# Graph layer: normalised node gather, edge messages, segment sums, two dense layers

A Trainium2 kernel in raw Bass, and a series of changes to it. Each change is traced through the code, then its result is given.

The kernel normalises 6272 padded nodes, stores their rows to `h_table`, and walks 124 chunks of 1664 edges as 31 turns of four slots. A chunk's 13 source tiles come from gathers on the GPSIMD queue, from four one-hot matmul tiles on the tensor engine, and, for the chunks in `ROW_CHUNKS`, from one tile that the sync queue fetches row by row into column 0 of `gath_wide`. The scalar engine copies edge data into `edge_near` and turns keys into one-hot form in `keyhot` for every chunk after the first; the vector engine picks candidates from `ps_cand`, adds edges and rows, and splits the result into segment ends. The tensor engine scatters the ends, the vector engine adds them into `agg`, and two dense layers follow part by part. Counting semaphores order everything; `summed` starts at 4, `cands_ready` at 8 and `act_hots` at 1.

## The inputs

The reference program's inputs, by name, type and shape:

~~~text
x: float32 [6250, 64]
src: int32 [206250]
dst: int32 [206250]
edge_attr_64: float32 [206250, 64]
L0_gnn_W1: float32 [64, 64]
L0_gnn_b1: float32 [64]
L0_gnn_W2: float32 [64, 64]
L0_gnn_b2: float32 [64]
~~~

## The kernel

This version passes the check below. Parts that the changes do not touch are left out, as marked.

~~~python
from contextlib import ExitStack
import numpy as np
import concourse.bass as bass
from concourse import mybir
from concourse.alu_op_type import AluOpType as ALU
ACT = mybir.ActivationFunctionType
F32 = mybir.dt.float32
I32 = mybir.dt.int32
AX_X = mybir.AxisListType.X
P = 128
D = 64
EPS = 1e-5
N_NODES = 6250
N_EDGES = 206250
NODES_PER_PART = -(-N_NODES // P)
NODES_PAD = NODES_PER_PART * P
GROUP = 7
N_GROUPS = NODES_PER_PART // GROUP
assert N_GROUPS * GROUP == NODES_PER_PART
TILES_PER_CHUNK = 13
CHUNK = TILES_PER_CHUNK * P
N_CHUNKS = -(-N_EDGES // CHUNK)
EDGES_PAD = N_CHUNKS * CHUNK
SLOTS = 4
PAIR = 2
PAIRS = SLOTS // PAIR
TURNS = N_CHUNKS // SLOTS
assert TURNS * SLOTS == N_CHUNKS
MARGIN = 8
WIN = 64
AGG_COLS = MARGIN + NODES_PAD + WIN
BLOCK = 64
ENDS = 2
SEGMENT_STEPS = 3
N_BLOCKS = NODES_PAD // BLOCK
BANK = 512
TURN_ROWS = (4, GROUP - 4)
TURNS_BESIDE = ((0, 1, 2, 3), (4, 5), (6,), ())
FIRST_HALF = 4
NEAR_CHUNKS, FAR_CHUNKS = slice(0, 3 * SLOTS), slice(3 * SLOTS, N_CHUNKS)
PART = 192
FIRST_PART_TURN = 2
LOOP_PARTS = TURNS - FIRST_PART_TURN
LOOP_NODES = LOOP_PARTS * PART
LAST_NODES = 6048
END_PARTS = ((LOOP_NODES, LAST_NODES), (LAST_NODES, NODES_PAD))
END_COLS = NODES_PAD - LOOP_NODES
PENULT, LAST = LOOP_PARTS, LOOP_PARTS + 1
N_PARTS = LOOP_PARTS + len(END_PARTS)
LAST_CHUNK = -(-LAST_NODES * N_EDGES // (N_NODES * CHUNK)) + 1
assert LOOP_NODES < LAST_NODES and N_CHUNKS - SLOTS < LAST_CHUNK < N_CHUNKS
WEIGHT_LOADS = 6
PE_TILES = (4, 4, 4, 4)
PE_FIRST = (4, 4, 4, 4)
PE_MAX = max(PE_TILES)
PE_TURN = sum(PE_TILES)
CHUNKS_FREE = 2
CANDS_FREE = CHUNKS_FREE * PE_TILES[0]
assert PE_FIRST[-1] == PE_TILES[-1] and PE_MAX >= max(PE_FIRST)
CAND = GROUP
ROW_SLOTS = (3, 1)
ROWS_AT = (16, 6)
ROWS_A_LOAD = 16
ROW_TILES = (TURNS - 1) * PAIRS * sum(ROWS_AT) // P
ROW_CHUNKS = [((-(-P * (k + 1) // sum(ROWS_AT)) - 1) // PAIRS + 1, ROW_SLOTS[k % 2]) for k in range(ROW_TILES)]
KEY_BLOCKS = N_GROUPS
KEYS_BEHIND = 1
POOL_LOW = 3
WARM_ROWS = (P, P - 1, P // 2)
FIRST_NEAR = 1
NEAR_GROUPS = sum(len(g) for g in TURNS_BESIDE[:FIRST_NEAR + 1])
CAND_BANKS = 4
F16 = mybir.dt.float16
BF16 = mybir.dt.bfloat16
SCALE = 2048.0
assert D ** 0.5 * SCALE < 65504
ROUND = 1.5 * 2.0 ** 23
def pe_tiles(t, u):
    return PE_FIRST[u] if t == 0 else PE_TILES[u]
def row_tiles(t, u):
    return int((t, u) in ROW_CHUNKS)
def pool_tiles(t, u):
    return TILES_PER_CHUNK - pe_tiles(t, u) - row_tiles(t, u)
def pe_before(t, u, i=0):
    return sum(pe_tiles(c // SLOTS, c % SLOTS) for c in range(t * SLOTS + u)) + i
def pool_through(t, u):
    return sum(pool_tiles(k, u) for k in range(t + 1))
def rows_through(t, u):
    return P * (ROW_CHUNKS.index((t, u)) // 2 + 1)
def cand_bank(t, u, i):
    return pe_before(t, u, i) % CAND_BANKS
def bank_uses_before(t, u, i):
    before = pe_before(t, u, i)
    return before - CAND_BANKS + 1 if before >= CAND_BANKS else None
def row_share(t, h, edges):
    begin = ((t - 1) * PAIRS + h) * sum(ROWS_AT) + (ROWS_AT[0] if edges else 0)
    return range(begin, min(begin + ROWS_AT[edges], P * ROW_TILES))
def build(nc, x_rows, x_t, src_t, src_rows, src_keys, src_cands, dst_t, base_t, edges_t, w1, b1, w2, b2, out):
    h_table = nc.dram_tensor("h_table", [NODES_PAD, D], F32, kind="Internal").ap()
    h_store = h_table.rearrange("(a p b) d -> p a (b d)", a=N_GROUPS, p=P)
    key_table = nc.dram_tensor("key_table", [P, P * PE_MAX], F16, kind="Internal").ap()
    with ExitStack() as ctx:
        def sb(name, shape, dt=F32):
            return ctx.enter_context(nc.sbuf_tensor(name, shape, dt))
        def sem(name):
            return ctx.enter_context(nc.semaphore(name))
        xh = sb("xh", [P, 2 * NODES_PER_PART, D])
        x_a = xh[:, 0:NODES_PER_PART, :]
        h_a = xh[:, NODES_PER_PART:, :]
# ... lines 110 to 140 left out
        offset = sb("offset", [P, N_CHUNKS, ENDS])
        place = sb("place", [P, N_CHUNKS, ENDS])
        place_max = sb("place_max", [P, 1])
        place_min = sb("place_min", [P, 1])
        side_min = sb("side_min", [P, 1])
        low = sb("low", [P, 1])
        apart = sb("apart", [P, 1])
        outside = sb("outside", [P, 1])
        outside_i = sb("outside_i", [1, 1], I32)
        idx_all = sb("idx_all", [P, N_CHUNKS, TILES_PER_CHUNK], I32)
        idx_again = sb("idx_again", [P, TILES_PER_CHUNK], I32)
        edge_pair = [sb(f"edge_pair{h}", [P, PAIR, TILES_PER_CHUNK, D]) for h in range(PAIRS)]
        edge = [edge_pair[u // PAIR][:, u % PAIR, :, :] for u in range(SLOTS)]
        gath_wide = [sb(f"gath{u}", [P, TILES_PER_CHUNK + (u in ROW_SLOTS), D]) for u in range(SLOTS)]
        gath = [gath_wide[u][:, 0:TILES_PER_CHUNK, :] for u in range(SLOTS)]
        row_idx = sb("row_idx", [len(ROW_CHUNKS), P], I32)
        parts = sb("parts", [P, ENDS, D, TILES_PER_CHUNK])
        msg = parts[:, 0, :, :].rearrange("p d r -> p (d r)").rearrange("p (r d) -> p r d", d=D)
        ends = [sb(f"ends{u}", [P, ENDS, D]) for u in range(SLOTS)]
        onehot = [sb(f"onehot{u}", [P, ENDS, WIN]) for u in range(SLOTS)]
        src_k = sb("src_k", [P, P * PE_MAX], I32)
        key_h = sb("key_h", [P, P * PE_MAX], F16)
        row_pick = sb("row_pick", [P, PAIR, P], F16)
        src_c = sb("src_c", [P, N_CHUNKS, PE_MAX], I32)
        warm = sb("warm", [P, len(WARM_ROWS), D])
        cand_mask = sb("cand_mask", [P, N_CHUNKS * PE_MAX, CAND])
        key_iota_i = sb("key_iota_i", [P, KEY_BLOCKS], I32)
        key_iota = sb("key_iota", [P, KEY_BLOCKS])
        key_bias = sb("key_bias", [P, KEY_BLOCKS])
        hot_bias = sb("hot_bias", [P, 1])
        table_hi = sb("table_hi", [P, KEY_BLOCKS, D, CAND], F16)
        table_lo = sb("table_lo", [P, KEY_BLOCKS, D, CAND], F16)
        key_pair = [sb(f"key_pair{h}", [P, PAIR, P * PE_MAX], F16) for h in range(PAIRS)]
        key = [key_pair[u // PAIR][:, u % PAIR, :] for u in range(SLOTS)]
        keyhot = [sb(f"keyhot{i}", [P, KEY_BLOCKS, P * PE_MAX], F16) for i in range(2)]
# ... lines 176 to 192 left out
        ps_edge = ctx.enter_context(nc.psum_tensor("ps_edge", [P, 2 * BANK], F32))
        ps = [ctx.enter_context(nc.psum_tensor(f"ps{i}", [P, BANK], F32)) for i in range(2)] + \
            [ps_edge[:, i * BANK:(i + 1) * BANK] for i in range(2)]
        edge_near = ps_edge[:, 0:TILES_PER_CHUNK * D].rearrange("p (r d) -> p r d", d=D)
        ps_cand = [ctx.enter_context(nc.psum_tensor(f"ps_cand{i}", [P, BANK], F32)) for i in range(CAND_BANKS)]
# ... lines 198 to 216 left out
        h_ready = sem("h_ready")
        h_stored = sem("h_stored")
        turned = sem("turned")
        turned_copied = sem("turned_copied")
# ... lines 221 to 227 left out
        masks_made = sem("masks_made")
        keys_spread = sem("keys_spread")
        table_hi_made = sem("table_hi_made")
        table_made = sem("table_made")
        key_loaded = [sem(f"key_loaded{h}") for h in range(PAIRS)]
        keyhot_ready = sem("keyhot_ready")
        cands_ready = sem("cands_ready")
        masked = sem("masked")
        selected = sem("selected")
        first_idx_loaded = sem("first_idx_loaded")
        late_idx_loaded = sem("late_idx_loaded")
        row_idx_loaded = sem("row_idx_loaded")
        rows_landed = [sem(f"rows_landed{s}") for s in ROW_SLOTS]
        edge_loaded = [sem(f"edge_loaded{h}") for h in range(PAIRS)]
        gathered = [sem(f"gathered{u}") for u in range(SLOTS)]
        slot_taken = sem("slot_taken")
        summed = sem("summed")
        edge_copied = sem("edge_copied")
        parted = sem("parted")
        ends_ready = sem("ends_ready")
        key_bias_made = sem("key_bias_made")
        key_distances = sem("key_distances")
        act_hots = sem("act_hots")
        scattered = sem("scattered")
        accumulated = sem("accumulated")
        warmed = sem("warmed")
        g_free = sem("g_free")
        g_idx_loaded = sem("g_idx_loaded")
# ... lines 256 to 264 left out
        layer1_done = sem("layer1_done")
        z1_ready = sem("z1_ready")
        layer2_done = sem("layer2_done")
        out_ready = sem("out_ready")
        out_stored = sem("out_stored")
        again_loaded = sem("again_loaded")
        again_layer1 = sem("again_layer1")
        again_z1 = sem("again_z1")
        again_layer2 = sem("again_layer2")
        again_out = sem("again_out")
        again_stored = sem("again_stored")
        def slot_rows(t, u):
            shift = int(u in ROW_SLOTS and not row_tiles(t, u))
            return gath_wide[u][:, shift:shift + TILES_PER_CHUNK, :]
        def gather_rows(rows, idx, tiles, signal, released=None):
            for r in range(tiles):
                if released is not None and r in released:
                    nc.gpsimd.wait_ge(cands_ready, released[r])
                nc.gpsimd.indirect_dma_start(
                    out=rows[:, r, :], out_offset=None, in_=h_table,
                    in_offset=bass.IndirectOffsetOnAxis(ap=idx[:, r:r + 1], axis=0),
                ).then_inc(signal, 16)
        def first(t):
            return isinstance(t, int) and t == 0
        def back(t, u, n):
            turns = (n - u + SLOTS - 1) // SLOTS
            return t - turns, u - n + turns * SLOTS
        def near(t, u):
            return u > 0 or not first(t)
        def iota_grid(n):
            return iota_f[:, 0:n].unsqueeze(1).to_broadcast([P, TILES_PER_CHUNK, n])
        def alone(t, u):
            return isinstance(t, int) and (t, u) == (TURNS - 1, SLOTS - 1)
        def scatter_window(t, u):
            return ps[1][:, 0:WIN] if alone(t, u) else ps[0][:, u % PAIR * WIN:(u % PAIR + 1) * WIN]
        def scatter_ends(u, bank, signal):
            for k in range(ENDS):
                last = nc.tensor.matmul(bank[k * D:(k + 1) * D, :], ends[u][:, k, :], onehot[u][:, k, :],
                                        start=True, stop=True)
            last.then_inc(signal, 1)
        def scatter_strays(bank, signal):
            for r in range(TILES_PER_CHUNK):
                half = slice(r % 2 * D, r % 2 * D + D)
                last = nc.tensor.matmul(bank[half, 0:BLOCK], msg[:, r, :], stray_hot[:, r, :], start=(r < 2),
                                        stop=(r >= TILES_PER_CHUNK - 2))
            last.then_inc(signal, 1)
        def turn_bank(g, k):
            return g % 2 * len(TURN_ROWS) + k
        def centre(engine, g):
            return engine.tensor_tensor(x_a[:, group_rows(g), :], x_a[:, group_rows(g), :],
                                        row_mean[:, group_rows(g)].unsqueeze(2).to_broadcast([P, GROUP, D]),
                                        ALU.subtract)
        def group_rows(g):
            return slice(g * GROUP, (g + 1) * GROUP)
        def first_layer(nodes, n, out, done):
            nc.tensor.matmul(out, w1_sb[:, :], agg[:, bass.ds(nodes + MARGIN, n)], start=True,
                             stop=True).then_inc(done, 1)
        def first_relu(out, bank, ready):
            nc.scalar.activation(out, bank, ACT.Relu, bias=b1_sb[:, 0:1]).then_inc(ready, 1)
        def second_layer(z1, out, done):
            nc.tensor.matmul(out, w2_sb[:, :], z1, start=True, stop=True).then_inc(done, 1)
        def add_residual(out, x, bank, ready):
            nc.vector.scalar_tensor_tensor(out=out, in0=bank, scalar=b2_sb[:, 0:1], in1=x, op0=ALU.add,
                                           op1=ALU.add).then_inc(ready, 1)
        part_bank = [ps[1][0:D, k * PART:(k + 1) * PART] for k in range(2)]
        def end_cols(part):
            start, stop = END_PARTS[part - LOOP_PARTS]
            return slice(start - LOOP_NODES, stop - LOOP_NODES)
        def end_bank(part, layer):
            start, stop = END_PARTS[part - LOOP_PARTS]
            return ps_cand[2 * (part - LOOP_PARTS) + layer][0:D, 0:stop - start]
        def first_end_layer(part, done):
            first_layer(END_PARTS[part - LOOP_PARTS][0], END_PARTS[part - LOOP_PARTS][1] - END_PARTS[part - LOOP_PARTS][0],
                        end_bank(part, 0), done)
        block = ctx.enter_context(nc.Block())
        @block.sync
        def _(sp):
            for g in range(1, N_GROUPS, 2):
                sp.dma_start(x_a[:, group_rows(g), :], x_rows[:, g, :, :]).then_inc(x_loaded[g], 16)
            sp.dma_start(src_k[:, :], src_keys).then_inc(keys_loaded, 16)
            sp.dma_start(idx_all[:, 0:SLOTS, :], src_t[:, 0:SLOTS, :]).then_inc(first_idx_loaded, 16)
            for h in range(PAIRS):
                sp.dma_start(edge_pair[h][:, :, :, :], edges_t[:, h * PAIR:(h + 1) * PAIR, :, :]
                             ).then_inc(edge_loaded[h], 16)
            for g in range(N_GROUPS):
                sp.wait_ge(h_ready, g + 1)
                sp.dma_start(h_store[:, g, :], h_a[:, group_rows(g), :].rearrange("p b d -> p (b d)")
                             ).then_inc(h_stored, 16)
            sp.wait_ge(keys_made, 1)
            sp.dma_start(key_table, key_h[:, :]).then_inc(keys_stored, 16)
            sp.wait_ge(keys_stored, 16)
            for h in range(1, PAIRS):
                sp.dma_start(key_pair[h][:, :, :].rearrange("p c e -> p (c e)"),
                             key_table[h * PAIR:(h + 1) * PAIR].rearrange("c e -> (c e)").partition_broadcast(P)
                             ).then_inc(key_loaded[h], 16)
            def fetch_rows(rows):
                while len(rows):
                    k, p = rows.start // P, rows.start % P
                    n = min(ROWS_A_LOAD, len(rows), P - p)
                    _, nodes = nc.values_load_multi_w_load_instructions(
                        row_idx[k:k + 1, p:p + n], engines=(mybir.EngineType.SP,), min_val=0, max_val=NODES_PAD - 1,
                        skip_runtime_bounds_check_because="the sources are node numbers")
                    for i, node in enumerate(nodes):
                        sp.dma_start(gath_wide[ROW_CHUNKS[k][1]][p + i:p + i + 1, 0, :], h_table[bass.ds(node, 1), :]
                                     ).then_inc(rows_landed[k % 2], 16)
                    rows = rows[n:]
            def load_pair(t, h):
                rows = bass.ds(t * SLOTS + h * PAIR, PAIR)
                end = (h + 1) * PAIR
                if (t, h) == (1, 0):
                    sp.wait_ge(keyhot_ready, 1)
                sp.wait_ge(act_hots, t * SLOTS + (end - SLOTS))
                sp.dma_start(key_pair[h][:, :, :].rearrange("p c e -> p (c e)"),
                             key_table[rows].rearrange("c e -> (c e)").partition_broadcast(P)
                             ).then_inc(key_loaded[h], 16)
                fetch_rows(row_share(t, h, False))
                sp.wait_ge(summed, t * SLOTS + end)
                sp.dma_start(edge_pair[h][:, :, :, :], edges_t[:, rows, :, :]).then_inc(edge_loaded[h], 16)
                if h == 0 or t <= FIRST_PART_TURN:
                    fetch_rows(row_share(t, h, True))
            sp.dma_start(idx_all[:, SLOTS:, :], src_t[:, SLOTS:, :]).then_inc(late_idx_loaded, 16)
            sp.dma_start(row_idx[:, :], src_rows).then_inc(row_idx_loaded, 16)
            sp.dma_start(b1_sb[:, :], b1).then_inc(weights_loaded, 16)
            for half in range(2):
                sp.dma_start(w1_sb[half * D:(half + 1) * D, :], w1).then_inc(weights_loaded, 16)
            sp.dma_start(w2_sb[:, :], w2).then_inc(weights_loaded, 16)
            sp.dma_start(b2_sb[:, :], b2).then_inc(weights_loaded, 16)
            sp.dma_start(end_x[:, :], x_t[:, LOOP_NODES:]).then_inc(weights_loaded, 16)
            sp.wait_ge(row_idx_loaded, 16)
            sp.wait_ge(h_stored, 16 * N_GROUPS)
            for t in range(1, FIRST_PART_TURN + 1):
                for h in range(PAIRS):
                    load_pair(t, h)
            sp.dma_start(part_x[:, :], x_t[:, 0:PART]).then_inc(part_loaded, 16)
            for t in range(FIRST_PART_TURN + 1, TURNS):
                for h in range(PAIRS):
                    load_pair(t, h)
                sp.wait_ge(out_ready, t - FIRST_PART_TURN)
                sp.dma_start(out[:, bass.ds(t * PART - (FIRST_PART_TURN + 1) * PART, PART)], part_out[:, :]
                             ).then_inc(out_stored, 16)
                fetch_rows(row_share(t, PAIRS - 1, True))
                sp.wait_ge(out_stored, t * 16 - 16 * FIRST_PART_TURN)
                sp.dma_start(part_x[:, :], x_t[:, bass.ds(t * PART - FIRST_PART_TURN * PART, PART)]
                             ).then_inc(part_loaded, 16)
            def store_end(part, ready, count, stored):
                sp.wait_ge(ready, count)
                sp.dma_start(out[:, END_PARTS[part - LOOP_PARTS][0]:END_PARTS[part - LOOP_PARTS][1]],
                             end_out[:, end_cols(part)]).then_inc(stored, 16)
            sp.wait_ge(out_ready, LOOP_PARTS)
            sp.dma_start(out[:, LOOP_NODES - PART:LOOP_NODES], part_out[:, :]).then_inc(out_stored, 16)
            store_end(PENULT, out_ready, PENULT + 1, out_stored)
            sp.wait_ge(flag_ready, 1)
            flag = sp.value_load(outside_i[0:1, 0:1], min_val=0, max_val=P)
            with sp.If(flag > 0):
                with sp.Fori(0, N_CHUNKS) as c:
                    sp.wait_ge(g_free, c + 1)
                    sp.dma_start(idx_again[:, :].rearrange("p (c r) -> p c r", c=1), src_t[:, bass.ds(c, 1), :]
                                 ).then_inc(g_idx_loaded, 16)
                    sp.dma_start(edge_pair[0][:, 0:1, :, :], edges_t[:, bass.ds(c, 1), :, :]).then_inc(g_edge_loaded, 16)
                sp.wait_ge(out_stored, 16 * LAST)
                with sp.Fori(0, LOOP_PARTS) as k:
                    sp.dma_start(part_x[:, :], x_t[:, bass.ds(k * PART, PART)]).then_inc(again_loaded, 16)
                    sp.wait_ge(again_out, k + 1)
                    sp.sem_inc(store_begun, 1)
                    sp.dma_start(out[:, bass.ds(k * PART, PART)], part_out[:, :]).then_inc(again_stored, 16)
                    sp.wait_ge(again_stored, k * 16 + 16)
                    sp.sem_inc(store_begun, 1)
# ... lines 432 to 436 left out
        def _(pool):
# ... lines 438 to 461 left out
            pool.wait_ge(first_idx_loaded, 16)
            pool.wait_ge(h_stored, 16 * N_GROUPS)
            def gather_chunk(t, u):
                if (t, u) == (1, 0):
                    pool.wait_ge(late_idx_loaded, 16)
                pool.wait_ge(summed, t * SLOTS + (u + 1))
                n, m, k = pool_tiles(t, u), pe_tiles(t, u), row_tiles(t, u)
                gather_rows(slot_rows(t, u)[:, k:, :], idx_all[:, t * SLOTS + u, k:], n, gathered[u],
                            {i * n // m: pe_before(t, u, i) + 1 for i in range(m)})
            pool.sem_inc(summed, SLOTS)
            pool.sem_inc(cands_ready, CANDS_FREE)
            for t in range(TURNS):
                for u in range(SLOTS):
                    gather_chunk(t, u)
            pool.wait_ge(warmed, 16 * len(WARM_ROWS))
            pool.wait_ge(flag_ready, 1)
            flag = pool.value_load(outside_i[0:1, 0:1], min_val=0, max_val=P)
# ... lines 479 to 485 left out
        def _(act):
# ... lines 487 to 493 left out
            def mean(g):
                act.wait_ge(dve_sums, g + 1)
                nc.scalar.activation(row_mean[:, group_rows(g)], row_sum[:, group_rows(g)], ACT.Copy,
                                     scale=1.0 / D).then_inc(mean_ready, 1)
            def square(g):
                act.wait_ge(centred, g + 1)
                nc.scalar.activation(x_sq[:, group_rows(g), :], x_a[:, group_rows(g), :], ACT.Square
                                     ).then_inc(squared, 1)
            def deviation(groups):
                j = slice(groups[0] * GROUP, (groups[-1] + 1) * GROUP)
                act.wait_ge(summed_sq, groups[-1] + 1)
                nc.scalar.activation(row_std[:, j], row_ssq[:, j], ACT.Sqrt, bias=eps_col[:, 0:1],
                                     scale=1.0 / D).then_inc(std_ready, 1)
# ... lines 507 to 514 left out
            def spread_keys():
                for u in range(PAIR):
                    act.wait_ge(keys_spread, u + 1)
                    nc.scalar.activation(key[u], ps_cand[CAND_BANKS - 1 - u][:, 0:P * PE_MAX], ACT.Copy
                                         ).then_inc(key_loaded[0], 16 // PAIR)
# ... lines 520 to 525 left out
            def zero_odd_half():
                act.wait_ge(ident_made, 1)
                nc.scalar.activation(agg[D:2 * D, :], iota_f[D:2 * D, 0:1].to_broadcast([D, AGG_COLS]), ACT.Copy,
                                     scale=0.0).then_inc(odd_half_zeroed, 1)
            agg_rows = agg[0:D, MARGIN:MARGIN + NODES_PAD].rearrange("d (a p b) -> d a b p", a=N_GROUPS, b=GROUP)
            def copy_turned(g):
                for k, n in enumerate(TURN_ROWS):
                    b = sum(TURN_ROWS[:k])
                    act.wait_ge(turned, g * len(TURN_ROWS) + k + 1)
                    nc.scalar.activation(agg_rows[:, g, b:b + n, :],
                                         ps[turn_bank(g, k)][0:D, 0:n * P].rearrange("d (b p) -> d b p", p=P),
                                         ACT.Copy).then_inc(turned_copied, 1)
            def copy_edges(t, u):
                if u % PAIR == 0 or first(t):
                    act.wait_ge(edge_loaded[u // PAIR], t * 16 + 16)
                nc.scalar.activation(edge_near, edge[u], ACT.Copy).then_inc(edge_copied, 1)
            def key_differences(t, u):
                n = pe_tiles(t, u) * P
                if u % PAIR == 0 or first(t):
                    act.wait_ge(key_loaded[u // PAIR], t * 16 + 16)
                if u >= 2 or not first(t):
                    act.wait_ge(cands_ready, pe_before(*back(t, u, 1)) + CANDS_FREE)
                for a in range(KEY_BLOCKS):
                    last = nc.scalar.activation(keyhot[u % 2][:, a, 0:n], key[u][:, P * PE_MAX - n:], ACT.Abs,
                                                bias=key_bias[:, a:a + 1])
                last.then_inc(key_distances, 1)
            def key_hots(t, u):
                n = pe_tiles(t, u) * P
                act.wait_ge(key_distances, t * SLOTS + u)
                nc.scalar.activation(keyhot[u % 2][:, :, 0:n], keyhot[u % 2][:, :, 0:n], ACT.Relu,
                                     bias=hot_bias[:, 0:1], scale=-1.0 / SCALE).then_inc(act_hots, 1)
            def compare_keys(t, u):
                key_differences(t, u)
                key_hots(t, u)
            def copy_next(t, u):
                act.wait_ge(parted, t * SLOTS + u)
                copy_edges(t, u)
            act.sem_inc(act_hots, 1)
            act.wait_ge(key_bias_made, 1)
            for u in range(SLOTS - 1):
                compare_keys(0, u + 1)
                for g in TURNS_BESIDE[u]:
                    copy_turned(g)
                if u == FIRST_NEAR:
                    act.wait_ge(turned_copied, NEAR_GROUPS * len(TURN_ROWS))
                    copy_edges(0, 1)
            copy_next(0, 2)
            zero_odd_half()
            compare_keys(1, 0)
            for u in range(1, SLOTS):
                copy_next(*back(1, u, 2))
                compare_keys(1, u)
            act.wait_ge(weights_loaded, 16 * WEIGHT_LOADS)
            for t in range(FIRST_PART_TURN, TURNS):
                for u in range(SLOTS):
                    if u == SLOTS - 1:
                        act.wait_ge(layer1_done, t - (FIRST_PART_TURN - 1))
                        first_relu(part_z1[:, :], part_bank[0], z1_ready)
                    copy_next(*back(t, u, 2))
                    compare_keys(t, u)
            copy_next(TURNS - 1, SLOTS - 2)
            copy_next(TURNS - 1, SLOTS - 1)
            act.wait_ge(layer1_done, PENULT + 1)
            first_relu(end_z1[:, end_cols(PENULT)], end_bank(PENULT, 0), z1_ready)
            act.wait_ge(flag_ready, 1)
            flag = act.value_load(outside_i[0:1, 0:1], min_val=0, max_val=P)
            with act.If(flag > 0):
                with act.Fori(0, N_CHUNKS) as c:
                    act.wait_ge(g_summed, c + 1)
                    nc.scalar.activation(msg, edge_sum, ACT.Relu).then_inc(g_msg, 1)
                with act.Fori(0, LOOP_PARTS) as k:
                    act.wait_ge(again_layer1, k + 1)
# ... lines 598 to 603 left out
        def _(dve):
            steps = [0]
            def then(ins):
                steps[0] += 1
                ins.then_inc(dve_step, 1)
                dve.wait_ge(dve_step, steps[0])
# ... lines 610 to 623 left out
            def quotient(out, steps_of, n):
                then(nc.vector.tensor_scalar(steps_of[0], n, 1.0 / CAND, -(CAND // 2) / CAND, ALU.mult, ALU.add))
                then(nc.vector.tensor_scalar(steps_of[1], steps_of[0], ROUND, None, ALU.add))
                return nc.vector.tensor_scalar(out, steps_of[1], -ROUND, None, ALU.add)
            def compare_first_keys():
                dve.wait_ge(key_loaded[0], 16)
                for a in range(KEY_BLOCKS):
                    last = nc.vector.tensor_scalar(keyhot[0][:, a, :], key[0], key_iota[:, a:a + 1], 1.0 / SCALE,
                                                   ALU.is_equal, ALU.mult)
                last.then_inc(keyhot_ready, 1)
# ... lines 634 to 637 left out
            def square_sums(g):
                dve.wait_ge(squared, g + 1)
                nc.vector.tensor_reduce(row_ssq[:, group_rows(g)], x_sq[:, group_rows(g), :], AX_X,
                                        ALU.add).then_inc(summed_sq, 1)
            def inverse(half, groups):
                j = slice(groups[0] * GROUP, (groups[-1] + 1) * GROUP)
                dve.wait_ge(std_ready, half + 1)
                then(nc.vector.reciprocal(row_rstd[:, j], row_std[:, j]))
            def scaled(g):
                nc.vector.scalar_tensor_tensor(
                    out=h_a[:, group_rows(g), :], in0=x_a[:, group_rows(g), :], scalar=0.0,
                    in1=row_rstd[:, group_rows(g)].unsqueeze(2).to_broadcast([P, GROUP, D]),
                    op0=ALU.max, op1=ALU.mult).then_inc(h_ready, 1)
# ... lines 651 to 669 left out
            def candidate_masks(t):
                n = SLOTS * PE_MAX
                return nc.vector.tensor_tensor(cand_mask[:, bass.ds(t * n, n), :],
                                               cand[:, bass.ds(t * SLOTS, SLOTS), :].rearrange("p c r -> p (c r)").unsqueeze(2)
                                               .to_broadcast([P, n, CAND]),
                                               iota_f[:, 0:CAND].unsqueeze(1).to_broadcast([P, n, CAND]),
                                               ALU.is_equal).then_inc(masks_made, 1)
            def candidate_numbers():
                then(nc.vector.tensor_copy(src_cf[:, :, :], src_c[:, :, :]))
                then(quotient(quot_c0[:, :, :], (quot_c0[:, :, :], quot_c1[:, :, :]), src_cf[:, :, :]))
                then(nc.vector.scalar_tensor_tensor(out=cand[:, :, :], in0=quot_c0[:, :, :], scalar=-float(CAND),
                                                    in1=src_cf[:, :, :], op0=ALU.mult, op1=ALU.add))
            def sides(chunks, k):
                r = k * (TILES_PER_CHUNK - 1)
                then(nc.vector.tensor_tensor(side[:, chunks, k, :], dst_i[:, chunks, :], dst_i[:, chunks, r:r + 1]
                                             .to_broadcast([P, chunks.stop - chunks.start, TILES_PER_CHUNK]),
                                             ALU.is_equal))
            def window_places(chunks):
                then(nc.vector.tensor_tensor(offset[:, chunks, :], dst_i[:, chunks, 0:TILES_PER_CHUNK:TILES_PER_CHUNK - 1],
                                             base_i[:, chunks].unsqueeze(2)
                                             .to_broadcast([P, chunks.stop - chunks.start, ENDS]), ALU.subtract))
                nc.vector.tensor_copy(place[:, chunks, 0], offset[:, chunks, 0])
                then(nc.vector.scalar_tensor_tensor(out=place[:, chunks, 1], in0=side[:, chunks, 0, TILES_PER_CHUNK - 1],
                                                    scalar=0.5, in1=offset[:, chunks, 1], op0=ALU.mult, op1=ALU.add))
            def covered_edges():
                then(nc.vector.tensor_tensor(stray[:, :, :], side[:, :, 0, :], side[:, :, 1, :], ALU.max))
            def least_covered():
                then(nc.vector.tensor_reduce(side_min[:, :], stray[:, :, :], mybir.AxisListType.XY, ALU.min))
# ... lines 698 to 716 left out
            def combine(t, u, between=None, ready=None):
# ... lines 718 to 722 left out
                for i in range(pe_tiles(t, u)):
                    buf = cand_bank(t, u, i)
                    mask = cand_mask[:, bass.ds(c * PE_MAX + (PE_MAX - pe_tiles(t, u) + i), 1), :]
                    dve.wait_ge(cands_ready, pe_before(t, u, i) + (1 + CANDS_FREE))
                    nc.vector.tensor_tensor(picked[i][:, :, :],
                                            ps_cand[buf][:, 0:D * CAND].rearrange("p (d b) -> p d b", b=CAND),
                                            mask.to_broadcast([P, D, CAND]), ALU.mult).then_inc(masked, 1)
                    if ready is not None:
                        segment_step(i, *ready)
                    dve.wait_ge(masked, pe_before(t, u, i) + 1)
                    nc.vector.tensor_reduce(slot_rows(t, u)[:, TILES_PER_CHUNK - pe_tiles(t, u) + i, :], picked[i][:, :, :], AX_X,
                                            ALU.add).then_inc(selected, 1)
                if between is not None:
                    dve.wait_ge(layer2_done, between - (FIRST_PART_TURN - 1))
                    dve.wait_ge(part_loaded, between * 16 - 16 * (FIRST_PART_TURN - 1))
                    add_residual(part_out[:, :], part_x[:, :], part_bank[1], out_ready)
                if ready is not None:
                    for step in range(pe_tiles(t, u), SEGMENT_STEPS):
                        segment_step(step, *ready)
                if u % 2 and not first(t):
                    dve.wait_ge(scattered, c - SLOTS + 1)
                nc.vector.tensor_tensor(onehot[u][:, :, :], iota_f[:, 0:WIN].unsqueeze(1).to_broadcast([P, ENDS, WIN]),
                                        place[:, bass.ds(c, 1), :].rearrange("p c k -> p (c k)").unsqueeze(2)
                                        .to_broadcast([P, ENDS, WIN]),
                                        ALU.is_equal)
            def sum_edges(t, u):
                if near(t, u):
                    dve.wait_ge(edge_copied, t * SLOTS + u)
                else:
                    dve.wait_ge(edge_loaded[u // PAIR], t * 16 + 16)
                dve.wait_ge(gathered[u], 16 * pool_through(t, u))
                if row_tiles(t, u):
                    dve.wait_ge(rows_landed[ROW_SLOTS.index(u)], 16 * rows_through(t, u))
                if alone(t, u):
                    dve.wait_ge(selected, pe_before(t, u, pe_tiles(t, u)))
                nc.vector.tensor_tensor(edge_near if near(t, u) else edge_sum, slot_rows(t, u),
                                        edge_near if near(t, u) else edge[u], ALU.add).then_inc(summed, 1)
            def part_edges(t, u):
                dve.wait_ge(summed, t * SLOTS + (u + 1 + SLOTS))
                for k in range(ENDS):
                    last = nc.vector.scalar_tensor_tensor(
                        out=parts[:, k, :, :], in0=(edge_near if near(t, u) else edge_sum).rearrange("p r d -> p d r"),
                        scalar=0.0,
                        in1=side[:, bass.ds(t * SLOTS + u, 1), k, :].rearrange("p c r -> p (c r)").unsqueeze(1)
                        .to_broadcast([P, D, TILES_PER_CHUNK]), op0=ALU.max, op1=ALU.mult)
                last.then_inc(parted, 1)
            def add_parts(t, u):
                dve.wait_ge(parted, t * SLOTS + u + 1)
                nc.vector.tensor_reduce(ends[u][:, :, :], parts[:, :, :, :], AX_X, ALU.add).then_inc(ends_ready, 1)
            def segment_step(step, t, u):
                if step == 0:
                    sum_edges(t, u)
                elif step == 1:
                    part_edges(t, u)
                elif step == 2:
                    add_parts(t, u)
            def window_base(t, u):
                return dve.value_load(base_i[0:1, bass.ds(t * SLOTS + u, 1)], min_val=0, max_val=N_NODES - 1)
            def accumulate(t, u, base=None, scattered_through=0, behind=False):
                if base is None:
                    base = window_base(t, u)
                dve.wait_ge(scattered, t * SLOTS + (u + 1 + scattered_through))
                if u % PAIR == 0 or not behind:
                    dve.wait_ge(accumulated, t * SLOTS + u + 1)
                window = bass.ds(base + MARGIN, WIN)
                nc.vector.tensor_tensor(agg[:, window], agg[:, window],
                                        scatter_window(t, u), ALU.add).then_inc(accumulated, 1)
            def chunk(t, u, since=2, between=None, late=(6, 5)):
                if u == 0:
                    candidate_masks(t)
                if u % 2:
                    for n in late:
                        accumulate(*back(t, u, n), scattered_through=n - late[-1], behind=True)
                if since >= 1:
                    combine(*back(t, u, 1), between, back(t, u, 2) if since >= 2 else None)
# ... lines 798 to 807 left out
            nc.vector.memset(agg[0:D, 0:MARGIN], 0.0)
            dve.wait_ge(turned_copied, N_GROUPS * len(TURN_ROWS))
            nc.vector.memset(agg[0:D, MARGIN + NODES_PAD:], 0.0).then_inc(accumulated, 1)
            for u in range(SLOTS):
# ... lines 812 to 841 left out
            with dve.If(flag > 0):
                dve.wait_ge(out_stored, 16 * LAST)
                nc.vector.tensor_scalar(offset[:, :, :], place[:, :, :], 0.0, None, ALU.is_ge).then_inc(g_step, 1)
                dve.wait_ge(g_step, 1)
                nc.vector.scalar_tensor_tensor(out=offset[:, :, :], in0=place[:, :, :], scalar=float(WIN),
# ... lines 847 to 860 left out
                with dve.Fori(0, N_CHUNKS) as c:
                    nc.vector.tensor_copy(stray_rel[:, :],
                                          stray[:, bass.ds(c, 1), :].rearrange("p c r -> p (c r)")).then_inc(g_step, 1)
                    dve.wait_ge(g_edge_loaded, c * 16 + 16)
                    dve.wait_ge(g_gathered, c * (16 * TILES_PER_CHUNK) + 16 * TILES_PER_CHUNK)
# ... lines 866 to 891 left out
        def _(pe):
            def turn_h(g):
                pe.wait_ge(ident_made, 1)
                pe.wait_ge(h_ready, g + 1)
                for k, n in enumerate(TURN_ROWS):
                    if g >= 2:
                        pe.wait_ge(turned_copied, (g - 2) * len(TURN_ROWS) + k + 1)
                    for i in range(n):
                        last = nc.tensor.transpose(ps[turn_bank(g, k)][0:D, i * P:(i + 1) * P],
                                                   h_a[:, g * GROUP + sum(TURN_ROWS[:k]) + i, :], ident[:, :])
                    last.then_inc(turned, 1)
# ... lines 903 to 930 left out
            def scatter_chunk(t, u):
                c = t * SLOTS + u
                if u % PAIR and not alone(t, u):
                    pe.wait_ge(accumulated, c + 1)
                pe.wait_ge(ends_ready, c + 1)
                scatter_ends(u, scatter_window(t, u), scattered)
# ... lines 937 to 940 left out
            for u in range(PAIR):
                nc.tensor.matmul(ps_cand[CAND_BANKS - 1 - u][:, 0:P * PE_MAX], row_pick[:, u, :], key_h[:, :],
                                 start=True, stop=True).then_inc(keys_spread, 1)
            first_candidates()
            for g in TURNS_BESIDE[0][2:]:
                turn_h(g)
            for u in range(1, SLOTS):
                candidates(0, u)
                for g in TURNS_BESIDE[u]:
                    turn_h(g)
            pe.wait_ge(turned_copied, N_GROUPS * len(TURN_ROWS))
            scatter_chunk(0, 0)
            def pair(t, u, layer):
                candidates(t, u)
                if layer and u >= PAIR:
                    pe.wait_ge(z1_ready, t - (FIRST_PART_TURN - 1))
                    second_layer(part_z1[:, :], part_bank[1], layer2_done)
                candidates(t, u + 1)
                scatter_chunk(*back(t, u, 3))
                scatter_chunk(*back(t, u, 2))
                if layer and u < PAIR:
                    first_layer(t * PART - FIRST_PART_TURN * PART, PART, part_bank[0], layer1_done)
# ... lines 963 to 970 left out
            pe.wait_ge(outside_ready, 1)
            pe.wait_ge(masked, pe_before(TURNS, 0))
            nc.tensor.matmul(ps_cand[3][0:1, BANK - 1:BANK], outside[:, :], ones_col[:, :], start=True,
                             stop=True).then_inc(outside_counted, 1)
            pe.wait_ge(accumulated, 1 + LAST_CHUNK)
            first_end_layer(PENULT, layer1_done)
# ... lines 977 to 1004 left out
def kernel(x, src, dst, edge_attr_64, L0_gnn_W1, L0_gnn_b1, L0_gnn_W2, L0_gnn_b2):
# ... lines 1006 to 1036 left out
    args = [nc.dram_tensor(name, a.shape, mybir.dt.from_np(a.dtype), kind="ExternalInput").ap()
            for name, a in arrays.items()]
    args.append(nc.dram_tensor("out", [D, NODES_PAD], F32, kind="ExternalOutput").ap())
# ... lines 1040 to 1043 left out
~~~

## The check

Each version is built for the chip and then run in the instruction-level simulator with its race detector on. The run must end, and the outputs must be finite and agree with the reference within bounds. A version can fail by a data race (a PSUM bank conflict among them), a semaphore race, a deadlock, NaN or inf, wrong values, a read of memory that it has not written, or a refusal by the build. The simulator fills memory that was never written with NaN and refuses most reads of bytes that still belong to an earlier tile.

## Change 1, to the kernel above

~~~diff
--- before.py
+++ after.py
@@ -60,7 +60,7 @@
 CAND = GROUP
 ROW_SLOTS = (3, 1)
 ROWS_AT = (16, 6)
-ROWS_A_LOAD = 16
+ROWS_A_LOAD = 4
 ROW_TILES = (TURNS - 1) * PAIRS * sum(ROWS_AT) // P
 ROW_CHUNKS = [((-(-P * (k + 1) // sum(ROWS_AT)) - 1) // PAIRS + 1, ROW_SLOTS[k % 2]) for k in range(ROW_TILES)]
 KEY_BLOCKS = N_GROUPS
@@ -573,16 +573,18 @@
             zero_odd_half()
             compare_keys(1, 0)
             for u in range(1, SLOTS):
+                key_differences(1, u)
                 copy_next(*back(1, u, 2))
-                compare_keys(1, u)
+                key_hots(1, u)
             act.wait_ge(weights_loaded, 16 * WEIGHT_LOADS)
             for t in range(FIRST_PART_TURN, TURNS):
                 for u in range(SLOTS):
                     if u == SLOTS - 1:
                         act.wait_ge(layer1_done, t - (FIRST_PART_TURN - 1))
                         first_relu(part_z1[:, :], part_bank[0], z1_ready)
+                    key_differences(t, u)
                     copy_next(*back(t, u, 2))
-                    compare_keys(t, u)
+                    key_hots(t, u)
             copy_next(TURNS - 1, SLOTS - 2)
             copy_next(TURNS - 1, SLOTS - 1)
             act.wait_ge(layer1_done, PENULT + 1)
~~~

The scalar engine now issues key_differences before copy_next and key_hots after it, and ROWS_A_LOAD falls from 16 to 4. Two things are to be checked: whether the cands_ready and key_loaded waits in key_differences can be met without the copy_next that now follows, and whether keyhot[u % 2] is overwritten only after the matmuls of two chunks earlier have read it.

With c = t * SLOTS + u, `key_differences` waits for `cands_ready` of 4(c - 1) + 8. The preset is 8 and each chunk gives 4, so this asks for the candidates of chunk c - 2. Their `key_hots` was issued two steps earlier, and their banks were last used by chunk c - 3. `combine` of chunk c - 3 carries the segment steps of chunk c - 4, whose `sum_edges` needs `edge_copied` of c - 4. Copies through chunk c - 3 are already issued, so the copy of c - 2 that now follows is not needed.

`key_loaded` comes from `load_pair`, behind `act_hots` 4t + end - 4 and the preceding pair's `summed` wait. For pair 0 these name chunks 4t - 3 and 4t - 5, for pair 1 chunks 4t - 1 and 4t - 3. Their hots and copies also precede this call.

The last reader of `keyhot[u % 2]` is the candidate work of chunk c - 2, and the same `cands_ready` wait stands ahead of the first write. `key_hots` still waits for `key_distances` of c. Batches of four leave 16 per row on `rows_landed`.

Verdict: it passes the check.

Result: the version passed the check.

## Change 2, to the kernel above

~~~diff
--- before.py
+++ after.py
@@ -59,10 +59,11 @@
 assert PE_FIRST[-1] == PE_TILES[-1] and PE_MAX >= max(PE_FIRST)
 CAND = GROUP
 ROW_SLOTS = (3, 1)
-ROWS_AT = (16, 6)
-ROWS_A_LOAD = 16
+ROWS_AT = (30, 8)
+ROWS_A_LOAD = 15
 ROW_TILES = (TURNS - 1) * PAIRS * sum(ROWS_AT) // P
 ROW_CHUNKS = [((-(-P * (k + 1) // sum(ROWS_AT)) - 1) // PAIRS + 1, ROW_SLOTS[k % 2]) for k in range(ROW_TILES)]
+SHORT_CHUNKS = ROW_CHUNKS[4::5]
 KEY_BLOCKS = N_GROUPS
 KEYS_BEHIND = 1
 POOL_LOW = 3
@@ -76,7 +77,7 @@
 assert D ** 0.5 * SCALE < 65504
 ROUND = 1.5 * 2.0 ** 23
 def pe_tiles(t, u):
-    return PE_FIRST[u] if t == 0 else PE_TILES[u]
+    return PE_FIRST[u] if t == 0 else PE_TILES[u] - int((t, u) in SHORT_CHUNKS)
 def row_tiles(t, u):
     return int((t, u) in ROW_CHUNKS)
 def pool_tiles(t, u):
~~~

ROWS_AT grows to (30, 8) and ROWS_A_LOAD becomes 15, and every fifth row chunk gives the tensor engine three tiles instead of four. Two things are to be checked: whether the counts on cands_ready and masked and the rotation of ps_cand agree across a three-tile chunk, and whether column 0 of gath_wide is refilled only after sum_edges has read that slot's previous row chunk.

`SHORT_CHUNKS` takes entries 4, 9 and 14 of 17 row chunks, the first being (9, 3). `pe_before` sums `pe_tiles`, and `cand_bank` and the waits of `combine` on `cands_ready` and `masked` are all computed from that sum, so counts and banks advance by three together. `pool_tiles` becomes 13 - 3 - 1 = 9. The printed counts agree.

Each place now takes 38 rows. `ROW_CHUNKS[2]` is (6, 3), chunk 27, with rows 256 to 383; entry 4 refills the same column from row 512. Row 512 lies in place 13, `load_pair(7, 1)`, in the first share, 494 to 523. That share precedes its own `summed` wait. The last waits passed are `act_hots` 28 and, in `load_pair(7, 0)`, `summed` 30, which is the sum of chunk 25.

`sum_edges(6, 3)` waits for 16 × 256 = 4096 on `rows_landed[0]`. Rows 512 to 523 can add 192 to that semaphore ahead of this wait, so the count does not stand for the rows through 383 alone. They can also overwrite column 0 before the addition reads it; the wait stands ahead of that read and is met first.

Verdict: it fails with a semaphore race.

Result: the version failed with a semaphore race.

~~~text
SemaphoreRace: DVE (I-23147) waits for semaphore $149 rows_landed3 >= 4096, which can be met by SP (I-1941) (incremented it to 2064), SP (I-1946) (incremented it to 2080), SP (I-1970) (incremented it to 2096), SP (I-1975) (incremented it to 2112), SP (I-1980) (incremented it to 2128), SP (I-1985) (incremented it to 2144), SP (I-1990) (incremented it to 2160), SP (I-1995) (incremented it to 2176), SP (I-2000) (incremented it to 2192), SP (I-2005) (incremented it to 2208), SP (I-2043) (incremented it to 2224), SP (I-2048) (incremented it to 2240), SP (I-2053) (incremented it to 2256), SP (I-2058) (incremented it to 2272), SP (I-2063) (incremented it to 2288), SP (I-2068) (incremented it to 2304), SP (I-2073) (incremented it to 2320), SP (I-2078) (incremented it to 2336), SP (I-2083) (incremented it to 2352), SP (I-2088) (incremented it to 2368), SP (I-2093) (incremented it to 2384), SP (I-2098) (incremented it to 2400), SP (I-2103) (incremented it to 2416), SP (I-2108) (incremented it to 2432), SP (I-2113) (incremented it to 2448), SP (I-2149) (incremented it to 2464), SP (I-2154) (incremented it to 2480), SP (I-2159) (incremented it to 2496), SP (I-2164) (incremented it to 2512), SP (I-2169) (incremented it to 2528), SP (I-2174) (incremented it to 2544), SP (I-2179) (incremented i [cut]
~~~

## Change 3, on top of change 1

~~~diff
--- before.py
+++ after.py
@@ -60,7 +60,7 @@
 CAND = GROUP
 ROW_SLOTS = (3, 1)
 ROWS_AT = (16, 6)
-ROWS_A_LOAD = 4
+ROWS_A_LOAD = 16
 ROW_TILES = (TURNS - 1) * PAIRS * sum(ROWS_AT) // P
 ROW_CHUNKS = [((-(-P * (k + 1) // sum(ROWS_AT)) - 1) // PAIRS + 1, ROW_SLOTS[k % 2]) for k in range(ROW_TILES)]
 KEY_BLOCKS = N_GROUPS
~~~

ROWS_A_LOAD goes back from 4 to 16, so fetch_rows reads up to sixteen node numbers at a time, while the split order of key_differences and key_hots stays. Two things are to be checked: whether every row of a share is still fetched exactly once and counted on rows_landed, and whether the sync engine's registers can hold sixteen node numbers until their transfers are issued.

`fetch_rows` takes `n = min(ROWS_A_LOAD, len(rows), P - p)`, issues one transfer for each of the n nodes, and cuts the range with `rows = rows[n:]`. A share of 16 inside one chunk is now one load, and a share of 6 is one load. Where a share crosses a chunk, `P - p` cuts it: rows 126 to 131 become 126 and 127 for entry 0, then 128 to 131 for entry 1. Every row is issued once and adds 16 to `rows_landed[k % 2]`. Each row chunk so adds 2048, and `sum_edges` waits for 2048 times its position among its slot's row chunks.

The n transfers of a batch are emitted before the loop loads again, and no later line uses `nodes`, so at most sixteen node numbers are live at a time. The split of `key_differences` and `key_hots` lies in the scalar block. The sync block is line for line that of the kernel at the head of the page, with the same `ROWS_A_LOAD = 16`, so its register demand is the one that kernel builds with.

Verdict: it passes the check.

Result: the version passed the check.

## Change 4, to the kernel above

~~~diff
--- before.py
+++ after.py
@@ -60,7 +60,7 @@
 CAND = GROUP
 ROW_SLOTS = (3, 1)
 ROWS_AT = (16, 6)
-ROWS_A_LOAD = 16
+ROWS_A_LOAD = 4
 ROW_TILES = (TURNS - 1) * PAIRS * sum(ROWS_AT) // P
 ROW_CHUNKS = [((-(-P * (k + 1) // sum(ROWS_AT)) - 1) // PAIRS + 1, ROW_SLOTS[k % 2]) for k in range(ROW_TILES)]
 KEY_BLOCKS = N_GROUPS
@@ -390,8 +390,6 @@
             sp.dma_start(w2_sb[:, :], w2).then_inc(weights_loaded, 16)
             sp.dma_start(b2_sb[:, :], b2).then_inc(weights_loaded, 16)
             sp.dma_start(end_x[:, :], x_t[:, LOOP_NODES:]).then_inc(weights_loaded, 16)
-            sp.wait_ge(row_idx_loaded, 16)
-            sp.wait_ge(h_stored, 16 * N_GROUPS)
             for t in range(1, FIRST_PART_TURN + 1):
                 for h in range(PAIRS):
                     load_pair(t, h)
@@ -402,7 +400,6 @@
                 sp.wait_ge(out_ready, t - FIRST_PART_TURN)
                 sp.dma_start(out[:, bass.ds(t * PART - (FIRST_PART_TURN + 1) * PART, PART)], part_out[:, :]
                              ).then_inc(out_stored, 16)
-                fetch_rows(row_share(t, PAIRS - 1, True))
                 sp.wait_ge(out_stored, t * 16 - 16 * FIRST_PART_TURN)
                 sp.dma_start(part_x[:, :], x_t[:, bass.ds(t * PART - FIRST_PART_TURN * PART, PART)]
                              ).then_inc(part_loaded, 16)
~~~

The waits on row_idx_loaded and h_stored leave the sync queue, together with the turn loop's fetch_rows call for the second pair's edge share, and ROWS_A_LOAD falls to 4. Two things are to be checked: whether row_idx and h_table are filled before fetch_rows reads them, and whether rows_landed still reaches every count that sum_edges waits for.

`sp.dma_start(row_idx[:, :], src_rows)` is issued on the sync queue and raises `row_idx_loaded` by 16 when it has landed. The first reader is `fetch_rows` in `load_pair(1, 0)`, whose share is rows 0 to 15 and whose first load takes `row_idx[0:1, 0:4]`. Between them the queue now passes `keyhot_ready` 1 and `act_hots` 2, which concern keys. The Trainium skill's page "DMA: Bandwidth & Descriptors" states that only the full completion count shows the data landed. Reader and writer share a queue, but nothing orders the load after the landing. The node numbers can be stale, on a chip as well.

`rows_landed` holds a further fault. Rows 126 to 131 belonged to the deleted call in turn 3, so row chunk 0 lands 126 rows, 2016 against the 2048 of `sum_edges(3, 3)`. `load_pair(4, 1)` then waits for `summed` 20, that very sum, and the queue stands still. This lies in turns 3 and 4; the unordered load of `row_idx` is in turn 1 and is met first.

Verdict: it fails with a data race.

Result: the version failed with a data race.

~~~text
RaceCondition: Single-core race (core 0)
READ(row_idx) without proper synchronization with prior op WRITE(row_idx) that updates row_idx_loaded to 16, but this READ only waited on row_idx_loaded >= 0. The prior op is SDMA packets on HWDGE queue of SP (qSPDynamicHW) engines 0,1,2,3,4,5,6,7,8,9 (#17 on engine 0).
Prior Instruction I-78 :  SP DMACopy out=[dt.int32@row_idx_set:[[128, 10], [1, 128]]] in=[dt.int32@src_rows_set:[[128, 10], [1, 128]]] queue=qSPDynamicHW mode=Copy oob_is_err=True cce_op=AluOpType.bypass single_packet=False ant_dge_precooked=True  update:S[row_idx_loaded]+=16
Current Instruction I-92 :  SP TensorLoad out=[R[SP_tmp_load_row_idx_88], R[SP_tmp_load_row_idx_89], R[SP_tmp_load_row_idx_90], R[SP_tmp_load_row_idx_91]] in=[dt.int32@row_idx_set:[[128, 1], [1, 4]]] 
~~~
